# A change to a kernel

A Trainium2 kernel in Tile for eight cores. Each change is traced through the code before it is run; then its result is given, and at the end why.

## The inputs

From the reference program:

~~~python
kernel_name = 'mk_xattn_seq_d1_seqx_r4_473709'
_drawn_inputs = setup_float32
def setup_float32(seed: int=0):
    np.random.seed(seed)
    _w = jnp.asarray
    def _rec_inputs():
        import jax
        import jax.numpy as jnp
        _rk = jax.random.key(0)
        x = -0.000125 + 0.9999 * jax.random.normal(jax.random.fold_in(_rk, 1), (2, 512, 512), jnp.float32)
        _lenS = 512 - jax.random.randint(jax.random.fold_in(_rk, 7), (2,), 0, max(1, 512 // 4) + 1, jnp.int32)
        _lenS2 = 1024 - jax.random.randint(jax.random.fold_in(_rk, 8), (2,), 0, max(1, 1024 // 4) + 1, jnp.int32)
        _ctx_1024P = jax.random.normal(jax.random.fold_in(_rk, 11), (2, 16, 256), jnp.float32)
        _ctx_1024c = jax.random.dirichlet(jax.random.fold_in(_rk, 511), 0.3 * jnp.ones((16,), jnp.float32), (2, 1024))
        _ctx_1024t = jnp.einsum('bsk,bkd->bsd', _ctx_1024c, _ctx_1024P)
        _ctx_1024t = _ctx_1024t * jax.lax.rsqrt(jnp.mean(jnp.square(_ctx_1024t)) + 1e-12) * 0.953939
        ctx_1024 = 4.13588e-05 + 0.999923 * (_ctx_1024t + 0.3 * jax.random.normal(jax.random.fold_in(_rk, 611), (2, 1024, 256), jnp.float32))
        return (x, ctx_1024)
    x, ctx_1024 = _rec_inputs()
    def _L0_xattn_setup():
        import jax, jax.numpy as jnp
        import numpy as np
        EPS = 1e-06
        def _rmsnorm(x, w):
            var = jnp.mean(jnp.square(x), axis=-1, keepdims=True)
            return x * jax.lax.rsqrt(var + EPS) * w
        key = jax.random.key(0)
        ks = jax.random.split(key, 6)
        B, N, M = (4, 1024, 512)
        d_model, memory_dim = (512, 256)
        hidden_states = jax.random.normal(ks[0], (B, N, d_model), dtype=jnp.float32)
        memory = jax.random.normal(ks[1], (B, M, memory_dim), dtype=jnp.float32)
        W_mem = jax.random.normal(ks[2], (d_model, memory_dim), dtype=jnp.float32) / np.sqrt(memory_dim)
        W_gate = jax.random.normal(ks[3], (d_model, 2 * d_model), dtype=jnp.float32) / np.sqrt(2 * d_model)
        b_gate = jax.random.normal(ks[4], (d_model,), dtype=jnp.float32) * 0.01
        norm_w = jnp.ones((d_model,), dtype=jnp.float32)
        return {'hidden_states': hidden_states, 'memory': memory, 'W_mem': W_mem, 'W_gate': W_gate, 'b_gate': b_gate, 'norm_w': norm_w}
    _L0_xattn_all = _L0_xattn_setup()
    _L0_xattn_in = {k: v for k, v in _L0_xattn_all.items() if k in ('W_mem', 'W_gate', 'b_gate', 'norm_w')}
    del _L0_xattn_all
    return {'x': x, 'ctx_1024': ctx_1024, 'L0_xattn_W_mem': _L0_xattn_in['W_mem'], 'L0_xattn_W_gate': _L0_xattn_in['W_gate'], 'L0_xattn_b_gate': _L0_xattn_in['b_gate'], 'L0_xattn_norm_w': _L0_xattn_in['norm_w']}
def setup_float32(seed=0):
    import zlib
    import numpy as np
    out = dict(_drawn_inputs(seed))
    spreads = {'L0_xattn_norm_w': (1.0, 0.2)}
    factors = {'L0_xattn_b_gate': 53.777}
    for name, (base, spread) in spreads.items():
        noise = np.random.default_rng([zlib.crc32(name.encode()), seed]).standard_normal(out[name].shape)
        drawn = base * np.exp(spread * noise) if base else spread * noise
        out[name] = jnp.asarray(drawn.astype(out[name].dtype))
    for name, factor in factors.items():
        out[name] = (out[name] * factor).astype(out[name].dtype)
    return out
def setup_inputs():
    return {k: jnp.asarray(v).astype(jnp.bfloat16) for k, v in setup_float32(0).items()}
~~~

## The kernel

This version passes the check below.

~~~python
import concourse.bass as bass
import concourse.tile as tile
from concourse import mybir
from concourse.kernels.custom_comms.operand import DstId, remote_transfer
from concourse.libnrt import (
    PhysicalAddress,
    get_dma_mask_from_physical,
    logical_to_physical_core_id,
)
BF = mybir.dt.bfloat16
F32 = mybir.dt.float32
ACTF = mybir.ActivationFunctionType
ALU = mybir.AluOpType
AX = mybir.AxisListType.X
ET = mybir.EngineType
P = 128
D = 512
E = 256
M = 1024
EPS = 1e-6
ROWS = (16, 16, 32, 32, 32)
SCALE = 1.0 / (D ** 0.5)
def input_shard_spec():
    return {
        "x": ("core_a", ("core_b", "hbm"), None),
        "ctx_1024": ("core_a", None, None),
        "L0_xattn_W_gate": (("core_b", "hbm"), None),
    }
def phys_of(arm, rank):
    base = arm.logical - arm.logical % 8 - 128 * (arm.logical // 128)
    return logical_to_physical_core_id(base + rank, arm.node_id_4, trn_type="TRN2")
def engines_of(mask):
    return [e for e in range(16) if mask >> e & 1]
def bits(engines):
    return sum(1 << e for e in engines)
def share(tc, cc, sem, src, dst):
    for arm in tc.SwitchCoreId([ET.Pool]):
        rank = arm.logical % 8
        me = arm.pa.phys
        masks = [get_dma_mask_from_physical(me, phys_of(arm, r)) for r in range(8)]
        taken, transfers = 0, []
        for r in range(rank - rank % 4, rank - rank % 4 + 4):
            use = bits(engines_of(masks[r] & ~taken)[:4])
            taken |= use
            pa = PhysicalAddress.from_phys(phys_of(arm, r))
            transfers.append(
                remote_transfer(
                    dst_ids=[DstId(rid=pa.rid, pnc=pa.pnc)], dma_engine_mask=use,
                    remote_sem=sem.sem, src=src, dst=dst[:, rank % 4],
                )
            )
        cc.remote_dma_fused(transfers)
def kernel(tc, ins, outs):
    nc = tc.nc
    x_d = ins["x"][0]
    ctx_d = ins["ctx_1024"][0]
    wm_d = ins["L0_xattn_W_mem"]
    wg_d = ins["L0_xattn_W_gate"]
    b_d = ins["L0_xattn_b_gate"]
    nw_d = ins["L0_xattn_norm_w"]
    out_d = outs[0]
    with (
        tc.tile_pool(name="sb", bufs=1) as sb,
        tc.tile_pool(name="ps", bufs=1, space=bass.MemoryType.PSUM) as ps,
    ):
        x = sb.tile([P, D], BF, name="x")
        ctx = sb.tile([P, 8, E], BF, name="ctx")
        wm = sb.tile([P, 4, E], BF, name="wm")
        wg = sb.tile([P, 2 * D], BF, name="wg")
        bias = sb.tile([1, D], BF, name="bias")
        nw = sb.tile([P, D], BF, name="nw")
        ident = sb.tile([P, P], BF, name="ident")
        ones = sb.tile([P, P], BF, name="ones")
        junk = sb.tile([P, D], BF, name="junk")
        mhalf = sb.tile([P, 1], F32, name="mhalf")
        xT = sb.tile([P, 4, P], BF, name="xT")
        xwT = sb.tile([P, 2, P], BF, name="xwT")
        ctxT = sb.tile([P, 2, M], BF, name="ctxT")
        wmT = sb.tile([P, 2, D], BF, name="wmT")
        slabx = sb.tile([P, 4, P], BF, name="slabx")
        slabm = sb.tile([P, 2, P], BF, name="slabm")
        g2s = sb.tile([P, 4, P], BF, name="g2s")
        wallx = sb.tile([P, 4, 4, P], BF, name="wallx")
        wallm = sb.tile([P, 4, 2, P], BF, name="wallm")
        allo = sb.tile([P, 8, D], BF, name="allo")
        mx = sb.tile([P, 1], F32, name="mx")
        neg = sb.tile([P, 512], F32, name="neg")
        negm = sb.tile([P, 1], F32, name="negm")
        fa = sb.tile([P, 1], F32, name="fa")
        ex = sb.tile([P, M], BF, name="ex")
        expT = sb.tile([P, 8, P], BF, name="expT")
        s2 = sb.tile([P, 2], F32, name="s2")
        s1 = sb.tile([P, 1], F32, name="s1")
        rs = sb.tile([P, 1], F32, name="rs")
        diag = sb.tile([P, P], BF, name="diag")
        rbs = sb.tile([P, P], F32, name="rbs")
        cT = sb.tile([P, 2, P], BF, name="cT")
        th = sb.tile([P, D], BF, name="th")
        t1 = sb.tile([P, D], BF, name="t1s")
        f = sb.tile([P, D], BF, name="f")
        fw = sb.tile([P, D], BF, name="fw")
        sq = sb.tile([P, D], BF, name="sq")
        ss = sb.tile([P, 1], F32, name="ss")
        v = sb.tile([P, 2], F32, name="v")
        rstd = sb.tile([P, 1], F32, name="rstd")
        o = sb.tile([P, D], BF, name="o")
        collective = tc.collective(
            replica_groups=[list(range(8))], shared_outs=[wallx[:], wallm[:], allo[:]],
            sems=2 + len(ROWS),
        )
        with collective as cc, tc.manual_schedule():
            sem_x, sem_m = cc.sems[0:2]
            sem_o = cc.sems[2:]
            nc.sync.dma_start(out=x[:], in_=x_d[:, :])
            nc.sync.dma_start(out=wg[:, 0:D], in_=wg_d[:, 0:D])
            nc.sync.dma_start(out=wm[:], in_=wm_d[:, :].rearrange("(c p) e -> p c e", p=P))
            ctx_r = ctx_d[:, :].rearrange("(p c) e -> p c e", c=8)
            for q in range(4):
                nc.sync.dma_start(
                    out=ctx[:, 2 * q : 2 * q + 2, :], in_=ctx_r[:, 2 * q : 2 * q + 2, :]
                )
            nc.sync.dma_start(out=bias[:], in_=b_d[:].unsqueeze(0))
            nc.sync.dma_start(out=wg[:, D : 2 * D], in_=wg_d[:, D : 2 * D])
            nc.sync.dma_start(out=nw[:], in_=nw_d[:].unsqueeze(0).to_broadcast([P, D]))
            nc.vector.memset(ones[:], 1.0)
            nc.vector.memset(junk[:], 0.0)
            nc.vector.memset(mhalf[:], -0.5)
            nc.gpsimd.affine_select(
                out=ident[:], in_=ones[:], compare_op=ALU.is_equal, fill=0.0, base=0,
                pattern=[[-1, P]], channel_multiplier=1,
            )
            nc.scalar.preload_act_table(ACTF.Exp)
            warm = ps.tile([P, D], F32, name="warm", tag="g", bufs=1)
            def fill(n, cols):
                for i in range(n):
                    nc.tensor.matmul(
                        warm[:, 0:cols], junk[:, 0:P], junk[:, 0:cols], start=True, stop=True
                    )
            fill(13, P)
            t = ps.tile([P, 4, P], BF, name="t0", tag="tr", bufs=2)
            for c in range(4):
                nc.tensor.transpose(t[:, c, :], x[:, c * P : (c + 1) * P], ident[:])
            nc.vector.tensor_copy(xT[:], t[:])
            def slab_turn(half, dst, tag):
                tw = ps.tile([P, 4, P], BF, name="tw", tag=tag, bufs=2 if tag == "tr" else 1)
                for c in range(4):
                    nc.tensor.transpose(
                        tw[:, c, :], wg[:, (4 * half + c) * P : (4 * half + c + 1) * P], ident[:]
                    )
                nc.scalar.copy(dst, tw[:])
            slab_turn(0, slabx[:], "sl")
            share(tc, cc, sem_x, slabx[:], wallx[:])
            fill(3, P)
            xw = [
                ps.tile([P, P], F32, name="xw0", tag="misc", bufs=1),
                ps.tile([P, P], F32, name="xw1", tag="mc", bufs=1),
            ]
            def project(eb):
                for dc in range(4):
                    nc.tensor.matmul(
                        xw[eb][:], wm[:, dc, eb * P : (eb + 1) * P], xT[:, dc, :],
                        start=dc == 0, stop=dc == 3,
                    )
                if eb == 0:
                    nc.vector.tensor_scalar_mul(xwT[:, eb, :], xw[eb][:], SCALE)
                else:
                    nc.scalar.mul(xwT[:, eb, :], xw[eb][:], SCALE)
            sc = [None, None]
            def turn(q):
                tag = ("tr", "tr", "sl", "sc1")[q]
                t = ps.tile([P, 2, 2, P], BF, name="t1", tag=tag, bufs=2 if q < 2 else 1)
                for eb in range(2):
                    for c in range(2):
                        nc.tensor.transpose(
                            t[:, eb, c, :], ctx[:, q * 2 + c, eb * P : (eb + 1) * P], ident[:]
                        )
                copy = nc.vector.tensor_copy if q % 2 else nc.scalar.copy
                copy(ctxT[:, :, q * E : (q + 1) * E], t[:].rearrange("p b c n -> p b (c n)"))
            def scores(h):
                sc[h] = ps.tile([P, 512], F32, name=f"sc{h}", tag=f"sc{h}", bufs=1)
                for eb in range(2):
                    nc.tensor.matmul(
                        sc[h][:], xwT[:, eb, :], ctxT[:, eb, h * 512 : (h + 1) * 512],
                        start=eb == 0, stop=eb == 1,
                    )
            project(0)
            turn(0)
            turn(1)
            project(1)
            turn(2)
            turn(3)
            scores(0)
            nc.vector.tensor_reduce(mx[:], sc[0][:], axis=AX, op=ALU.max, negate=True)
            slab_turn(1, g2s[:], "tr")
            scores(1)
            nc.vector.tensor_tensor_reduce(
                out=neg[:], in0=sc[1][:], in1=junk[:], scale=-1.0, scalar=mx[:],
                op0=ALU.add, op1=ALU.min, accum_out=negm[:],
            )
            nc.scalar.activation(
                ex[:, 0:512], sc[0][:], ACTF.Exp, bias=mx[:], accum_out=s2[:, 0:1]
            )
            nc.scalar.activation(fa[:], mx[:], ACTF.Exp, bias=negm[:], scale=-1.0)
            nc.scalar.activation(
                ex[:, 512:1024], sc[1][:], ACTF.Exp, bias=negm[:], accum_out=s2[:, 1:2]
            )
            nc.vector.tensor_scalar_mul(ex[:, 0:512], ex[:, 0:512], fa[:])
            g = [
                ps.tile([P, E], F32, name="g0", tag="g", bufs=1),
                ps.tile([P, E], F32, name="g1", tag="misc", bufs=1),
            ]
            for h in range(2):
                nc.tensor.matmul(
                    g[h][:], ones[0:1, :], bias[:, h * E : (h + 1) * E], start=True, stop=False
                )
            cc.wait_inc(sem_x, 16, acquire=[wallx[:]])
            def gate_x(h):
                for k in range(4):
                    nc.tensor.matmul(
                        g[h][:], xT[:, k, :], wallx[:, 2 * h : 2 * h + 2, k, :],
                        start=False, stop=False,
                    )
            mp = ps.tile([P, 2, P], F32, name="mp", tag="mc", bufs=1)
            for eb in range(2):
                for dc in range(4):
                    nc.tensor.matmul(
                        mp[:, eb, :], wm[:, dc, eb * P : (eb + 1) * P], g2s[:, dc, :],
                        start=dc == 0, stop=dc == 3,
                    )
            nc.vector.tensor_copy(slabm[:], mp[:])
            share(tc, cc, sem_m, slabm[:], wallm[:])
            gate_x(0)
            gate_x(1)
            nc.vector.scalar_tensor_tensor(
                s1[:], s2[:, 0:1], fa[:], s2[:, 1:2], op0=ALU.mult, op1=ALU.add
            )
            for k in range(4):
                tag = ("tr", "tr", "sc0", "mc")[k]
                t = ps.tile([P, 2, P], BF, name="t4", tag=tag, bufs=2 if k < 2 else 1)
                for c in range(2):
                    nc.tensor.transpose(
                        t[:, c, :], ex[:, (2 * k + c) * P : (2 * k + c + 1) * P], ident[:]
                    )
                copy = nc.scalar.copy if k % 2 else nc.vector.tensor_copy
                copy(expT[:, 2 * k : 2 * k + 2, :], t[:])
                if k == 0:
                    nc.vector.reciprocal(rs[:], s1[:])
            nc.vector.tensor_scalar_mul(diag[:], ident[:], rs[:])
            tm = ps.tile([P, 2, 4, P], BF, name="tm", tag="sl", bufs=1)
            def turn_w(eb):
                for c in range(4):
                    nc.tensor.transpose(tm[:, eb, c, :], wm[:, c, eb * P : (eb + 1) * P], ident[:])
            turn_w(0)
            nc.scalar.mul(wmT[:, 0, :], tm[:, 0].rearrange("p c n -> p (c n)"), 0.5)
            cs = [
                ps.tile([P, P], F32, name="cs0", tag="sc1", bufs=1),
                ps.tile([P, P], F32, name="cs1", tag="tr", bufs=2),
            ]
            def context(eb, chunks):
                for c in chunks:
                    nc.tensor.matmul(
                        cs[eb][:], ctx[:, c, eb * P : (eb + 1) * P], expT[:, c, :],
                        start=c == 0, stop=c == 7,
                    )
            context(0, (0, 1))
            context(1, (0, 1))
            context(0, (2, 3))
            context(1, (2, 3))
            rb = ps.tile([P, P], F32, name="rb", tag="tr", bufs=2)
            nc.tensor.matmul(rb[:], ones[:], diag[:], start=True, stop=True)
            nc.scalar.copy(rbs[:], rb[:])
            context(0, (4, 5, 6, 7))
            nc.vector.tensor_mul(cT[:, 0, :], cs[0][:], rbs[:])
            context(1, (4, 5, 6, 7))
            nc.vector.tensor_mul(cT[:, 1, :], cs[1][:], rbs[:])
            turn_w(1)
            nc.vector.tensor_scalar_mul(wmT[:, 1, :], tm[:, 1].rearrange("p c n -> p (c n)"), 0.5)
            cc.wait_inc(sem_m, 16, acquire=[wallm[:]])
            mc = [
                ps.tile([P, E], F32, name="mc0", tag="sc0", bufs=1),
                ps.tile([P, E], F32, name="mc1", tag="mc", bufs=1),
            ]
            halves = [slice(0, E), slice(E, D)]
            for h in range(2):
                for eb in range(2):
                    nc.tensor.matmul(
                        g[h][:], cT[:, eb, :], wallm[:, 2 * h : 2 * h + 2, eb, :],
                        start=False, stop=eb == 1,
                    )
                nc.scalar.activation(th[:, halves[h]], g[h][:], ACTF.Tanh, scale=0.5)
            for h in range(2):
                for eb in range(2):
                    nc.tensor.matmul(
                        mc[h][:], cT[:, eb, :], wmT[:, eb, halves[h]], start=eb == 0, stop=eb == 1
                    )
                nc.vector.scalar_tensor_tensor(
                    t1[:, halves[h]], th[:, halves[h]], 1.0, mc[h][:], op0=ALU.add, op1=ALU.mult
                )
            for hs in halves:
                nc.vector.tensor_add(f[:, hs], t1[:, hs], x[:, hs])
            nc.scalar.activation(
                sq[:, halves[0]], f[:, halves[0]], ACTF.Square, scale=D ** -0.5, accum_out=ss[:]
            )
            nc.vector.tensor_tensor_reduce(
                out=sq[:, halves[1]], in0=f[:, halves[1]], in1=f[:, halves[1]],
                scale=1.0 / D, scalar=EPS, op0=ALU.mult, op1=ALU.add, accum_out=v[:, 0:1],
            )
            nc.gpsimd.tensor_tensor(v[:, 1:2], v[:, 0:1], ss[:], op=ALU.add)
            nc.gpsimd.tensor_tensor(rstd[:], v[:, 1:2], mhalf[:], op=ALU.pow)
            nc.vector.tensor_mul(fw[:], f[:], nw[:])
            nc.vector.tensor_scalar_mul(o[:], fw[:], rstd[:])
            out_r = out_d[:, :, :].rearrange("b (r p) d -> p (b r) d", p=P)
            pieces = [
                (slice(sum(ROWS[:k]), sum(ROWS[: k + 1])), sem_o[k]) for k in range(len(ROWS))
            ]
            for arm in tc.SwitchCoreId([ET.Pool, ET.SP]):
                rank = arm.logical % 8
                pd = phys_of(arm, 0)
                pa = PhysicalAddress.from_phys(pd)
                m8 = bits(engines_of(get_dma_mask_from_physical(arm.pa.phys, pd))[:8])
                if rank:
                    for r, sem in pieces:
                        cc.remote_dma(
                            allo[r, rank, :], o[r, :], remote_sem=sem,
                            pid=pa.pnc, routing_id=pa.rid, dma_engine_mask=m8,
                        )
                else:
                    nc.sync.dma_start(out=out_r[:, 0, :], in_=o[:])
                    for r, sem in pieces:
                        cc.wait_inc(sem, 56, acquire=[allo[r]])
                        nc.sync.dma_start(out=out_r[r, 1:8, :], in_=allo[r, 1:8, :])
~~~

## The check

Each version is built for the chip and then run in the instruction-level simulator with its race detector on. The run must end, and the outputs must be finite and agree with the reference within bounds. A version can fail by a data race, a semaphore race, a deadlock, NaN or inf, wrong values, a read of memory that it has not written, or a refusal by the build. The simulator fills memory that was never written with NaN and refuses most reads of bytes that still belong to an earlier tile. Tile gives a tile its slot at its first write; tiles of one tag take their slots in the order in which the code first writes them, while other ready work may be reordered; a deadlock over slots is found when the kernel is built.

## Change 1, to the kernel above

~~~diff
--- before.py
+++ after.py
@@ -83,15 +83,14 @@
         wallx = sb.tile([P, 4, 4, P], BF, name="wallx")
         wallm = sb.tile([P, 4, 2, P], BF, name="wallm")
         allo = sb.tile([P, 8, D], BF, name="allo")
-        mx = sb.tile([P, 1], F32, name="mx")
-        neg = sb.tile([P, 512], F32, name="neg")
+        mx = sb.tile([P, 2], F32, name="mx")
         negm = sb.tile([P, 1], F32, name="negm")
         fa = sb.tile([P, 1], F32, name="fa")
         ex = sb.tile([P, M], BF, name="ex")
         expT = sb.tile([P, 8, P], BF, name="expT")
         s2 = sb.tile([P, 2], F32, name="s2")
         s1 = sb.tile([P, 1], F32, name="s1")
-        rs = sb.tile([P, 1], F32, name="rs")
+        cas = sb.tile([P, E], BF, name="cas")
         diag = sb.tile([P, P], BF, name="diag")
         rbs = sb.tile([P, P], F32, name="rbs")
         cT = sb.tile([P, 2, P], BF, name="cT")
@@ -113,13 +112,16 @@
             sem_o = cc.sems[2:]
             nc.sync.dma_start(out=x[:], in_=x_d[:, :])
             nc.sync.dma_start(out=wg[:, 0:D], in_=wg_d[:, 0:D])
-            nc.sync.dma_start(out=wm[:], in_=wm_d[:, :].rearrange("(c p) e -> p c e", p=P))
+            nc.scalar.dma_start(out=bias[:], in_=b_d[:].unsqueeze(0))
             ctx_r = ctx_d[:, :].rearrange("(p c) e -> p c e", c=8)
-            for q in range(4):
-                nc.sync.dma_start(
-                    out=ctx[:, 2 * q : 2 * q + 2, :], in_=ctx_r[:, 2 * q : 2 * q + 2, :]
-                )
-            nc.sync.dma_start(out=bias[:], in_=b_d[:].unsqueeze(0))
+            wm_r = wm_d[:, :].rearrange("(c p) e -> p c e", p=P)
+            pairs = [slice(2 * q, 2 * q + 2) for q in range(4)]
+            nc.sync.dma_start(out=ctx[:, pairs[0], :], in_=ctx_r[:, pairs[0], :])
+            nc.sync.dma_start(out=ctx[:, pairs[1], :], in_=ctx_r[:, pairs[1], :])
+            nc.sync.dma_start(out=wm[:, pairs[0], :], in_=wm_r[:, pairs[0], :])
+            nc.sync.dma_start(out=wm[:, pairs[1], :], in_=wm_r[:, pairs[1], :])
+            nc.sync.dma_start(out=ctx[:, pairs[2], :], in_=ctx_r[:, pairs[2], :])
+            nc.sync.dma_start(out=ctx[:, pairs[3], :], in_=ctx_r[:, pairs[3], :])
             nc.sync.dma_start(out=wg[:, D : 2 * D], in_=wg_d[:, D : 2 * D])
             nc.sync.dma_start(out=nw[:], in_=nw_d[:].unsqueeze(0).to_broadcast([P, D]))
             nc.vector.memset(ones[:], 1.0)
@@ -131,12 +133,10 @@
             )
             nc.scalar.preload_act_table(ACTF.Exp)
             warm = ps.tile([P, D], F32, name="warm", tag="g", bufs=1)
-            def fill(n, cols):
-                for i in range(n):
-                    nc.tensor.matmul(
-                        warm[:, 0:cols], junk[:, 0:P], junk[:, 0:cols], start=True, stop=True
-                    )
-            fill(13, P)
+            for i in range(13):
+                nc.tensor.matmul(
+                    warm[:, 0:P], junk[:, 0:P], junk[:, 0:P], start=True, stop=True
+                )
             t = ps.tile([P, 4, P], BF, name="t0", tag="tr", bufs=2)
             for c in range(4):
                 nc.tensor.transpose(t[:, c, :], x[:, c * P : (c + 1) * P], ident[:])
@@ -150,61 +150,57 @@
                 nc.scalar.copy(dst, tw[:])
             slab_turn(0, slabx[:], "sl")
             share(tc, cc, sem_x, slabx[:], wallx[:])
-            fill(3, P)
-            xw = [
-                ps.tile([P, P], F32, name="xw0", tag="misc", bufs=1),
-                ps.tile([P, P], F32, name="xw1", tag="mc", bufs=1),
-            ]
-            def project(eb):
-                for dc in range(4):
-                    nc.tensor.matmul(
-                        xw[eb][:], wm[:, dc, eb * P : (eb + 1) * P], xT[:, dc, :],
-                        start=dc == 0, stop=dc == 3,
-                    )
-                if eb == 0:
-                    nc.vector.tensor_scalar_mul(xwT[:, eb, :], xw[eb][:], SCALE)
-                else:
-                    nc.scalar.mul(xwT[:, eb, :], xw[eb][:], SCALE)
-            sc = [None, None]
             def turn(q):
-                tag = ("tr", "tr", "sl", "sc1")[q]
-                t = ps.tile([P, 2, 2, P], BF, name="t1", tag=tag, bufs=2 if q < 2 else 1)
+                tag = ("tr", "tr", "sl", "tr")[q]
+                t = ps.tile([P, 2, 2, P], BF, name="t1", tag=tag, bufs=2 if tag == "tr" else 1)
                 for eb in range(2):
                     for c in range(2):
                         nc.tensor.transpose(
                             t[:, eb, c, :], ctx[:, q * 2 + c, eb * P : (eb + 1) * P], ident[:]
                         )
-                copy = nc.vector.tensor_copy if q % 2 else nc.scalar.copy
+                copy = nc.scalar.copy if q == 2 else nc.vector.tensor_copy
                 copy(ctxT[:, :, q * E : (q + 1) * E], t[:].rearrange("p b c n -> p b (c n)"))
-            def scores(h):
-                sc[h] = ps.tile([P, 512], F32, name=f"sc{h}", tag=f"sc{h}", bufs=1)
-                for eb in range(2):
-                    nc.tensor.matmul(
-                        sc[h][:], xwT[:, eb, :], ctxT[:, eb, h * 512 : (h + 1) * 512],
-                        start=eb == 0, stop=eb == 1,
-                    )
-            project(0)
             turn(0)
             turn(1)
-            project(1)
+            xw = [
+                ps.tile([P, P], F32, name="xw0", tag="misc", bufs=1),
+                ps.tile([P, P], F32, name="xw1", tag="mc", bufs=1),
+            ]
+            for d2 in range(2):
+                for eb in range(2):
+                    for dc in (2 * d2, 2 * d2 + 1):
+                        nc.tensor.matmul(
+                            xw[eb][:], wm[:, dc, eb * P : (eb + 1) * P], xT[:, dc, :],
+                            start=dc == 0, stop=dc == 3,
+                        )
+            nc.vector.tensor_scalar_mul(xwT[:, 0, :], xw[0][:], SCALE)
+            nc.scalar.mul(xwT[:, 1, :], xw[1][:], SCALE)
             turn(2)
             turn(3)
-            scores(0)
-            nc.vector.tensor_reduce(mx[:], sc[0][:], axis=AX, op=ALU.max, negate=True)
+            sc = [
+                ps.tile([P, 512], F32, name="sc0", tag="sc0", bufs=1),
+                ps.tile([P, 512], F32, name="sc1", tag="sc1", bufs=1),
+            ]
+            def scores(h, lo, hi):
+                for eb in range(2):
+                    nc.tensor.matmul(
+                        sc[h][:, lo:hi], xwT[:, eb, :], ctxT[:, eb, h * 512 + lo : h * 512 + hi],
+                        start=eb == 0, stop=eb == 1,
+                    )
+            scores(0, 0, 512)
+            nc.vector.tensor_reduce(mx[:, 0:1], sc[0][:], axis=AX, op=ALU.max, negate=True)
             slab_turn(1, g2s[:], "tr")
-            scores(1)
-            nc.vector.tensor_tensor_reduce(
-                out=neg[:], in0=sc[1][:], in1=junk[:], scale=-1.0, scalar=mx[:],
-                op0=ALU.add, op1=ALU.min, accum_out=negm[:],
-            )
+            scores(1, 0, 256)
+            scores(1, 256, 512)
+            nc.vector.tensor_reduce(mx[:, 1:2], sc[1][:], axis=AX, op=ALU.max, negate=True)
+            nc.vector.tensor_tensor(negm[:], mx[:, 0:1], mx[:, 1:2], op=ALU.min)
             nc.scalar.activation(
-                ex[:, 0:512], sc[0][:], ACTF.Exp, bias=mx[:], accum_out=s2[:, 0:1]
-            )
-            nc.scalar.activation(fa[:], mx[:], ACTF.Exp, bias=negm[:], scale=-1.0)
+                ex[:, 0:512], sc[0][:], ACTF.Exp, bias=mx[:, 0:1], accum_out=s2[:, 0:1]
+            )
+            nc.scalar.activation(fa[:], mx[:, 0:1], ACTF.Exp, bias=negm[:], scale=-1.0)
             nc.scalar.activation(
                 ex[:, 512:1024], sc[1][:], ACTF.Exp, bias=negm[:], accum_out=s2[:, 1:2]
             )
-            nc.vector.tensor_scalar_mul(ex[:, 0:512], ex[:, 0:512], fa[:])
             g = [
                 ps.tile([P, E], F32, name="g0", tag="g", bufs=1),
                 ps.tile([P, E], F32, name="g1", tag="misc", bufs=1),
@@ -213,45 +209,56 @@
                 nc.tensor.matmul(
                     g[h][:], ones[0:1, :], bias[:, h * E : (h + 1) * E], start=True, stop=False
                 )
-            cc.wait_inc(sem_x, 16, acquire=[wallx[:]])
-            def gate_x(h):
-                for k in range(4):
-                    nc.tensor.matmul(
-                        g[h][:], xT[:, k, :], wallx[:, 2 * h : 2 * h + 2, k, :],
-                        start=False, stop=False,
-                    )
-            mp = ps.tile([P, 2, P], F32, name="mp", tag="mc", bufs=1)
-            for eb in range(2):
-                for dc in range(4):
-                    nc.tensor.matmul(
-                        mp[:, eb, :], wm[:, dc, eb * P : (eb + 1) * P], g2s[:, dc, :],
-                        start=dc == 0, stop=dc == 3,
-                    )
-            nc.vector.tensor_copy(slabm[:], mp[:])
-            share(tc, cc, sem_m, slabm[:], wallm[:])
-            gate_x(0)
-            gate_x(1)
-            nc.vector.scalar_tensor_tensor(
-                s1[:], s2[:, 0:1], fa[:], s2[:, 1:2], op0=ALU.mult, op1=ALU.add
-            )
-            for k in range(4):
-                tag = ("tr", "tr", "sc0", "mc")[k]
-                t = ps.tile([P, 2, P], BF, name="t4", tag=tag, bufs=2 if k < 2 else 1)
-                for c in range(2):
-                    nc.tensor.transpose(
-                        t[:, c, :], ex[:, (2 * k + c) * P : (2 * k + c + 1) * P], ident[:]
-                    )
-                copy = nc.scalar.copy if k % 2 else nc.vector.tensor_copy
-                copy(expT[:, 2 * k : 2 * k + 2, :], t[:])
-                if k == 0:
-                    nc.vector.reciprocal(rs[:], s1[:])
-            nc.vector.tensor_scalar_mul(diag[:], ident[:], rs[:])
             tm = ps.tile([P, 2, 4, P], BF, name="tm", tag="sl", bufs=1)
             def turn_w(eb):
                 for c in range(4):
                     nc.tensor.transpose(tm[:, eb, c, :], wm[:, c, eb * P : (eb + 1) * P], ident[:])
             turn_w(0)
             nc.scalar.mul(wmT[:, 0, :], tm[:, 0].rearrange("p c n -> p (c n)"), 0.5)
+            mp = ps.tile([P, 2, P], F32, name="mp", tag="mc", bufs=1)
+            for eb in range(2):
+                for dc in range(4):
+                    nc.tensor.matmul(
+                        mp[:, eb, :], wm[:, dc, eb * P : (eb + 1) * P], g2s[:, dc, :],
+                        start=dc == 0, stop=dc == 3,
+                    )
+            nc.vector.tensor_copy(slabm[:], mp[:])
+            share(tc, cc, sem_m, slabm[:], wallm[:])
+            cc.wait_inc(sem_x, 16, acquire=[wallx[:]])
+            def gate_x(h, chunks):
+                for k in chunks:
+                    nc.tensor.matmul(
+                        g[h][:], xT[:, k, :], wallx[:, 2 * h : 2 * h + 2, k, :],
+                        start=False, stop=False,
+                    )
+            gate_x(0, (0, 1, 2))
+            tA = ps.tile([P, 4, P], BF, name="tA", tag="tr", bufs=2)
+            for c in range(4):
+                nc.tensor.transpose(tA[:, c, :], ex[:, c * P : (c + 1) * P], ident[:])
+            for k in range(2):
+                nc.vector.tensor_copy(expT[:, pairs[k], :], tA[:, pairs[k], :])
+            gate_x(0, (3,))
+            gate_x(1, (0, 1, 2, 3))
+            ca = ps.tile([P, E], F32, name="ca", tag="tr", bufs=2)
+            def context_a(chunks):
+                for c in chunks:
+                    nc.tensor.matmul(
+                        ca[:], expT[:, c, :], ctx[:, c, :], start=c == 0, stop=c == 3
+                    )
+            context_a((0, 1))
+            tB = ps.tile([P, 4, P], BF, name="tB", tag="mc", bufs=1)
+            for c in range(4):
+                nc.tensor.transpose(tB[:, c, :], ex[:, (4 + c) * P : (5 + c) * P], ident[:])
+            context_a((2, 3))
+            nc.vector.scalar_tensor_tensor(
+                s1[:], s2[:, 0:1], fa[:], s2[:, 1:2], op0=ALU.mult, op1=ALU.add
+            )
+            nc.gpsimd.tensor_scalar(diag[:], ident[:], s1[:], None, op0=ALU.divide)
+            for c in range(4):
+                copy = nc.scalar.copy if c % 2 else nc.vector.tensor_copy
+                copy(expT[:, 4 + c, :], tB[:, c, :])
+            nc.vector.tensor_scalar_mul(cas[:, 0:P], ca[:, 0:P], fa[:])
+            nc.scalar.mul(cas[:, P:E], ca[:, P:E], fa[:])
             cs = [
                 ps.tile([P, P], F32, name="cs0", tag="sc1", bufs=1),
                 ps.tile([P, P], F32, name="cs1", tag="tr", bufs=2),
@@ -260,18 +267,24 @@
                 for c in chunks:
                     nc.tensor.matmul(
                         cs[eb][:], ctx[:, c, eb * P : (eb + 1) * P], expT[:, c, :],
-                        start=c == 0, stop=c == 7,
-                    )
-            context(0, (0, 1))
-            context(1, (0, 1))
-            context(0, (2, 3))
-            context(1, (2, 3))
-            rb = ps.tile([P, P], F32, name="rb", tag="tr", bufs=2)
+                        start=c == 4, stop=False,
+                    )
+            def add_a(eb):
+                nc.tensor.matmul(
+                    cs[eb][:], cas[:, eb * P : (eb + 1) * P], ident[:], start=False, stop=True
+                )
+            context(0, (4,))
+            context(1, (4,))
+            context(0, (5,))
+            context(1, (5,))
+            rb = ps.tile([P, P], F32, name="rb", tag="sc0", bufs=1)
             nc.tensor.matmul(rb[:], ones[:], diag[:], start=True, stop=True)
             nc.scalar.copy(rbs[:], rb[:])
-            context(0, (4, 5, 6, 7))
+            context(0, (6, 7))
+            add_a(0)
             nc.vector.tensor_mul(cT[:, 0, :], cs[0][:], rbs[:])
-            context(1, (4, 5, 6, 7))
+            context(1, (6, 7))
+            add_a(1)
             nc.vector.tensor_mul(cT[:, 1, :], cs[1][:], rbs[:])
             turn_w(1)
             nc.vector.tensor_scalar_mul(wmT[:, 1, :], tm[:, 1].rearrange("p c n -> p (c n)"), 0.5)
~~~

### Trace

1. The hunks in order.
 - Tiles: `mx` becomes [P,2]. `neg` and `rs` go. `cas` [P,E] BF is new.
 - Loads: `bias` moves to the Activation queue. `wm` is loaded in two pieces and `ctx` in four, through `pairs`.
 - Warm-up: `fill` is inlined for 13 matmuls, and the later three go.
 - Projection: turns 0 and 1 come first, `xw` (tags misc, mc) is filled in halves, and `turn(3)` uses tag tr.
 - Scores: `sc[1]` is filled as columns 0:256 and 256:512. `mx[:, 1:2]` and a min make `negm`. The scaling of `ex` by `fa` goes.
 - Middle: `tm` and `turn_w(0)`, then `mp` and the second share, move ahead of the wait on `sem_x`. `gate_x` takes chunks. `tA` (tr), `ca` (tr) and `tB` (mc) are new, and `diag` comes from GpSimd.
 - Context: `cs` covers chunks 4 to 7 plus `add_a`. `rb` moves to tag sc0.

2. Names and coverage. `neg` and `rs` have no remaining reader: `diag` now reads `s1`. `fill` has no remaining call. `pairs` is (0:2, 2:4, 4:6, 6:8). `wm[:, pairs[0], :]` and `wm[:, pairs[1], :]` cover the four chunks of `wm`, and the four `ctx` loads cover eight. `bias` is written before `bias[:, h * E : (h + 1) * E]` reads it. The `cas` columns 0:P and P:E are both written before `add_a`.

3. PSUM banks. The tags are g, tr (2), sl, misc, mc, sc0 and sc1, which is eight banks. `tm` is 2*4*128*2 = 2048 bytes, exactly one bank. `ca` is 1024 bytes, `tA` and `tB` are 1024 each. SBUF shrinks by the 2 KiB of `neg` and gains 512 bytes.

4. Slots of tr, in order of first write: t0 in A, turn 0 in B, turn 1 in A, turn 3 in B, `tw` of slab_turn(1) in A, `tA` in B, `ca` in A, `cs1` in B. Does one need a release that comes only later? `tA` needs turn 3's vector copy, which precedes it. `ca` needs the scalar copy into `g2s`, written before the exponentials. `cs1` needs the two `expT` copies out of `tA`, also written earlier. No cycle here.

5. The other tags. sl: slabx's `tw`, turn 2, `tm`; the last waits for turn 2's scalar copy. mc: `xw1`, `mp`, `tB`, `mc1`; `mp` needs `nc.scalar.mul(xwT[:, 1, :], ...)`, `tB` needs `nc.vector.tensor_copy(slabm[:], mp[:])`, and `mc1` needs the four `tB` copies. sc0: `sc0`, `rb`, `mc0`; `rb` needs the first Exp and `mc0` needs the copy into `rbs`. sc1: `sc1`, `cs0`; `cs0` needs the Exp with `negm`. misc and g keep one handover each. Every release is written before the dependent first write.

6. Does the halved projection break accumulation? The order is eb0 dc0,1; eb1 dc0,1; eb0 dc2,3; eb1 dc2,3. `xw0` and `xw1` sit in different banks, so the start at dc==0 of eb1 cannot clear `xw0`'s bits. Each group starts once and stops at dc 3.

7. `scores(1, 0, 256)` and then `scores(1, 256, 512)` share a bank. The second pair's start clears the bits of the whole bank in the quadrants written. By then the first pair has issued eb 0 and eb 1, so nothing more is added to columns 0:256. The Trainium skill's page "PSUM — Partial Sum Buffer" states that only bits are cleared and the data stays. The reduction reads 512 good columns.

8. Softmax algebra. `mx[:, 0:1]` = -m0, `mx[:, 1:2]` = -m1, and the min is -max(m0, m1) = `negm`. `fa` = exp(m0 + negm) is at most 1. The first half of `ex` is exp(s - m0), at most 1, and the second is exp(s + negm), also at most 1. `s1` = s2[0]*fa + s2[1] is consistent with both. No overflow and no zero divisor appears.

9. Is the lost scaling of `ex[:, 0:512]` restored? `ca[:]` takes `expT[:, c, :]` as stationary and `ctx[:, c, :]` as moving, giving [query, e]. There `fa` is a per-partition scalar, so `cas` holds fa times the first-half sum, for chunks 0 to 3. `add_a` gives out[m,n] = sum over k of cas[k, eb*P+m] * ident[k,n] = cas[n, eb*P+m], which is the [e, query] layout of `cs[eb]`. `context` covers (4), (5), (6,7) for each eb. All eight chunks count once.

10. Accumulation flags of that part. `cs[eb]` starts at c==4 and ends in `add_a` with stop=True; the two are in different banks. `ca` starts at 0 and stops at 3. Between its parts, four transposes clear bits only in the bank of `tB`, mc. The open groups g0 and g1 lie in g and misc; the transposes of `tA` and `tB` go to tr and mc. Nothing clears their bits.

11. Bank conflict: `nc.vector.tensor_scalar_mul(cas[:, 0:P], ca[:, 0:P], fa[:])` and `nc.scalar.mul(cas[:, P:E], ca[:, P:E], fa[:])` read one bank from two engines, and the `tB` copies alternate engines likewise. On hardware even two reads collide. Tile tracks dependences per bank and serializes any two engines on one bank within a tensor, so these pairs get waits. The PE writes of `tm[:, 1]` after ScalarE's read of `tm[:, 0]` are covered by the same tracking.

12. Cross-engine order around the moved share. GpSimd runs affine_select, share x, share m, `diag`, then the tail. Share m needs `slabm`, which needs `mp`, which needs `g2s` and `wm`; none depends on the `sem_x` wait. Every core sends both slabs without needing a peer's second one. The increments per semaphore stay four senders on four engines each, 16.

13. Can the fixed engine orders cross? PE's `context(0, (4,))` needs VectorE's copy of `tB` chunk 0. VectorE before that needs `tA` and `s1`, which need only earlier PE work and the exponentials. `rb` needs `diag`, which needs `s1`. ScalarE copies chunks 1 and 3 and its `cas` half, then `rbs`. PE's `add_a(0)` needs `cas`, hence `context_a((2, 3))`, already issued. No loop forms.

14. Operand rules. `diag` is built on GpSimd from `ident` and `s1`, both SBUF, so no PSUM access arises; 0/s1 is 0 and the diagonal is 1/s1. Whether GpSimd's tensor_scalar accepts divide, the Trainium skill does not say. `nc.scalar.mul` with the column `fa[:]`: the page "ScalarE: Activation LUTs" allows a scale as a [128,1] pointer operand, and ScalarE reads PSUM legally. The builder's acceptance of the column in `mul` is not printed. `rb` multiplies all-ones by `diag` and gives 1/s1[q] in every row.

15. Precision: `cas` is rounded to bf16 once, while the removed product had rounded `ex` to bf16 once more. The error is of the same size, and the accumulation remains fp32.

16. Weighing: slots, flags, layout and semaphore counts all close. The riskiest new accesses are the split reads of `ca` by two engines, closed by Tile's per-bank serialization. Remaining doubt lies in the two instruction forms of step 14. The forecast is that this version will pass.

Verdict before the run: it passes the check (chance of passing: 83 in 100).

### Result

The version was refused by the build.

~~~text
AssertionError: tensor_scalar on nc.gpsimd: op0=divide and op1=bypass must each be one of bypass, add, subtract, mult, max, min, is_equal, is_gt, is_ge, is_le, is_lt, the Pool engine's TENSOR_SCALAR op set (neuron-cc: NCC_IXCG966 "Instruction engine check failed (Pool)"; a bit-vector op pair is a Vector-engine-only form there, NCC_IBIR766). not_equal and the bit-vector ops run on nc.vector.tensor_scalar; divide, pow, mod and abs_max on neither engine's tensor_scalar
~~~

## Trying a fix

The message names `op0=divide` on `nc.gpsimd`'s tensor_scalar; the listed set has mult but no divide, and `op1=bypass` is in the set. The only such line is `nc.gpsimd.tensor_scalar(diag[:], ident[:], s1[:], None, op0=ALU.divide)`. Step 14 left that form open. The change set it off when it removed `rs` and its reciprocal and put the division into `diag`. VectorE's tensor_scalar refuses divide as well, so moving the line there would not help. A repair has to supply 1/s1 as a column: `nc.vector.reciprocal` into a restored `rs`, as the passing kernel had it. GpSimd then multiplies `ident` by `rs`, so `diag` stays on the engine that the change chose. No other printed line uses divide.

~~~diff
--- before.py
+++ after.py
@@ -91,4 +91,5 @@
         s2 = sb.tile([P, 2], F32, name="s2")
         s1 = sb.tile([P, 1], F32, name="s1")
+        rs = sb.tile([P, 1], F32, name="rs")
         cas = sb.tile([P, E], BF, name="cas")
         diag = sb.tile([P, P], BF, name="diag")
@@ -254,5 +255,6 @@
                 s1[:], s2[:, 0:1], fa[:], s2[:, 1:2], op0=ALU.mult, op1=ALU.add
             )
-            nc.gpsimd.tensor_scalar(diag[:], ident[:], s1[:], None, op0=ALU.divide)
+            nc.vector.reciprocal(rs[:], s1[:])
+            nc.gpsimd.tensor_scalar(diag[:], ident[:], rs[:], None, op0=ALU.mult)
             for c in range(4):
                 copy = nc.scalar.copy if c % 2 else nc.vector.tensor_copy
~~~

Both ops of the patched call, mult and bypass, are in the message's list. `rs` follows `s1` on VectorE and GpSimd's multiply waits for it, so no loop of waits is added; the small column fits where `neg` was freed. Each diagonal entry is still 1/s1 and the rest is 0. The remaining risk is a second refusal hidden by the first, chiefly `nc.scalar.mul` with the column `fa[:]`. That risk looks modest. Chance of passing: 85 in 100.

The patched version passed the check.

The run confirms that the patched version builds and gives values within bounds, so the refused operation was the only obstacle for this check; it was not run on a chip. The patch cures the fault. It gives up the single-instruction division and the removal of `rs`, and puts one more VectorE instruction ahead of the `tB` copies. `diag` stays on GpSimd. The column of 1/s1 was one repair and not, as the try has it, the only one: `diag` could hold `s1` on its diagonal, with the reciprocal taken of `rb`; that form was not run.

## Why change 1 failed

The operations that `tensor_scalar` may take on GpSimd are a closed list, and a legal formula on legal operands does not widen it. The rule comes from the builder's message. Before the change, `diag` came from a VectorE reciprocal and a multiplication, so no divide was asked for. The refusal falls during the build; slots, semaphores and values play no part.

On a chip. The build refuses this version, so no program exists and nothing reaches a chip.

The trace in hindsight. Step 14 reached the line and asked the right question, "Whether GpSimd's tensor_scalar accepts divide", and left it open. It had just worked out 0/s1 and 1/s1, and step 16 forecast a pass with the point as remaining doubt. Legal arithmetic and SBUF operands were allowed to stand for a legal operation on that engine. The printed code gave no precedent for the form: the passing kernel has no `tensor_scalar` on GpSimd, and its `op=ALU.pow` there is a `tensor_tensor`, a different instruction.

Step 16 named the split reads of `ca` as the riskiest access. The patched version keeps them unchanged, along with the `nc.scalar.mul` that takes the column `fa[:]`, so neither was a fault under this check.

To carry over. When a change moves arithmetic to GpSimd's `tensor_scalar` or gives it a new operation, check that operation against the Pool set for that very instruction; divide, pow, mod and abs_max are outside it and are refused on VectorE's `tensor_scalar` too, and a `tensor_tensor` elsewhere that uses pow proves nothing about `tensor_scalar`.
